# A change to a kernel

A Trainium2 kernel in raw Bass. Each change is traced through the code before it is run; then its result is given, and at the end why.

## The inputs

From the reference program:

~~~python
kernel_name = 'mk_gnn_ffn_d1_gnn_r8_111f4b'
~~~

The reference program's inputs, by name, type and shape:

~~~text
x: float32 [1250, 512]
src: int32 [20000]
dst: int32 [20000]
edge_attr_512: float32 [20000, 512]
L0_gnn_W1: float32 [512, 512]
L0_gnn_b1: float32 [512]
L0_gnn_W2: float32 [512, 512]
L0_gnn_b2: float32 [512]
L0_gnn_gamma: float32 [512]
L0_gnn_beta: float32 [512]
L0_ffn_router_w: float32 [8, 512]
L0_ffn_w_gate: float32 [8, 512, 1024]
L0_ffn_w_up: float32 [8, 512, 1024]
L0_ffn_w_down: float32 [8, 1024, 512]
~~~

## The kernel

This version passes the check below. Parts that the changes do not touch are left out, as marked.

~~~python
from contextlib import ExitStack
import concourse.bass as bass
from concourse import mybir
F32 = mybir.dt.float32
F32R = mybir.dt.float32r
F16 = mybir.dt.float16
I32 = mybir.dt.int32
ALU = mybir.AluOpType
ACT = mybir.ActivationFunctionType
AX = mybir.AxisListType
P = 128
BANK = 512
EPS = 1e-5
FAR = -3.0e38
def gnn_moe_program(nc, x, src, dst, edge_attr, W1, b1, W2, b2, gamma, beta,
                    router_w, w_gate, w_up, w_down, out):
    N, D = x.shape
    E = src.shape[0]
    NX, _, H = w_gate.shape
    NT = -(-N // P)
    LASTN = N - (NT - 1) * P
    NP = NT * P
    KD, KH = D // P, H // P
    J = 4
    STEP = P * J
    NFULL = E // STEP
    TAILP = E - NFULL * STEP
    NSTEP = NFULL + 1
    RING = 5
    ROUNDS = NSTEP // RING
    assert NSTEP % RING == 0 and 0 < TAILP <= P
    SLOTS = (2 * N + NX * P) // P
    SURE = -(-2 * N // P)
    CHUNKS = [(0, BANK), (BANK, BANK), (2 * BANK, NP - 2 * BANK)]
    NC = len(CHUNKS)
    EARLY = CHUNKS[0][1] // P
    LATER = [(EARLY + (NT - EARLY) * m // (KD - 1), EARLY + (NT - EARLY) * (m + 1) // (KD - 1))
             for m in range(KD - 1)]
    TURNED = (3, 4, 7, 2)
    NOWHERE = 2048
    GROUPS = [(0, 3), (3, 6), (6, 9), (9, NT)]
    HALF = NT // 2
    GUC, DC = KD, 2
    PIECE = 2 * H
    SRING = 3
# ... lines 46 to 48 left out
    RROWS = 8
    assert (GUC + DC) % SRING == 0 and PIECE == KH // DC * D
    xn_dram = nc.dram_tensor("xn_rows", [N, D], F32, kind="Internal").ap()
    x2_dram = nc.dram_tensor("x2_rows", [NP, D], F32, kind="Internal").ap()
    sum_dram = nc.dram_tensor("sum_rows", [NP + P, D], F32, kind="Internal").ap()
    with ExitStack() as ctx:
        def sb(name, shape, dt=F32):
            return ctx.enter_context(nc.sbuf_tensor(name, shape, dt))
        def sem(name):
            return ctx.enter_context(nc.semaphore(name))
        KB = 1024
        base = -(-nc.sbuf_base // 64) * 64
        O_XN, O_AGG, O_RAW, O_G = 20 * KB, 40 * KB, 60 * KB, 84 * KB
        ctx.enter_context(nc.sbuf_tensor("arena", [P, 188 * KB + 64], mybir.dt.uint8))
        def at(name, offset, shape, dt=F32):
            return nc.alloc_sbuf_tensor_at(name, [P, *shape], dt, offset=base + offset)
# ... lines 65 to 74 left out
        raw = at("raw", O_RAW, [SRING, PIECE])
# ... lines 76 to 83 left out
        W1_h, W2_h, W2_l = (at(n, O_G + (80 + 8 * i) * KB, [KD, D], F32R)
                            for i, n in enumerate(("W1_h", "W2_h", "W2_l")))
        W1_l = at("W1_l", O_RAW, [KD, D], F32R)
        x2T = at("x2T", O_AGG, [4, KD, P])
        hot = at("hot", O_G + 72 * KB, [2 * NT, P], F16)
        slotE = at("slotE", O_G + 77 * KB, [2 * NT, SLOTS], F16)
        slotB = at("slotB", O_AGG + 8 * KB, [2 * NT, SLOTS], F16)
        slotW = at("slotW", O_AGG + 16 * KB, [2 * NT, 3, SLOTS], F16)
        def pieces(name, *places):
            return [at(f"{name}{i}", O_G + k * KB, [PIECE], F32R) for i, k in enumerate(places)]
# ... lines 94 to 97 left out
        before = sb("before", [P, P], F16)
        ones = sb("ones", [P, P], F16)
        node = sb("node", [P, NP], F16)
# ... lines 101 to 103 left out
        valid = sb("valid", [P, NT])
# ... lines 105 to 124 left out
        L = sb("L", [P, NT, NX])
# ... lines 126 to 130 left out
        M = sb("M", [P, NT, NX], F16)
# ... lines 132 to 134 left out
        w12 = sb("w12", [P, 2, NT])
        wt = sb("wt", [P, 3, NT])
        cnt_i = sb("cnt_i", [P, 2, NX], I32)
        tiles = sb("tiles", [P, NX])
        first = sb("first", [P, NX + 1])
        last_i = sb("last_i", [1, 1], I32)
        cmp7 = sb("cmp7", [1, 2, SLOTS, NX - 1], F16)
        tile_f = sb("tile_f", [1, 3, SLOTS])
        tile_v = sb("tile_v", [1, 3, SLOTS], I32)
# ... lines 144 to 150 left out
        nobody = sb("nobody", [P, 1])
        unused = sb("unused", [P, SLOTS])
        target = sb("target", [P, SLOTS], I32)
        w_rest = sb("w_rest", [P, 2, 2 * NT])
        w_part = sb("w_part", [P, 3, 2 * NT], F16)
        w_sum = sb("w_sum", [P, SLOTS])
        w_slot = sb("w_slot", [P, SLOTS])
        ps = ctx.enter_context(nc.psum_tensor("ps", [P, 8, BANK], F32))
        def sems(names):
            return [sem(n) for n in names.split()]
        s_const, s_padx, s_padids, s_zero, s_fill = sems("s_const s_padx s_padids s_zero s_fill")
        s_xin = [sem(f"s_xin{g}") for g in range(len(GROUPS))]
        s_var, s_std, s_shift, s_xna, s_xnv, s_xnd = sems("s_var s_std s_shift s_xna s_xnv s_xnd")
        s_agg0, s_xnt, s_xntc = sems("s_agg0 s_xnt s_xntc")
        s_ids, s_idf, s_span, s_tps, s_idx, s_spanv = sems("s_ids s_idf s_span s_tps s_idx s_spanv")
        s_vec, s_w12, s_w12h, s_w12l, s_dve = sems("s_vec s_w12 s_w12h s_w12l s_dve")
        s_ea = [sem(f"s_ea{r}") for r in range(RING)]
        s_xg = [sem(f"s_xg{r}") for r in range(RING)]
        s_idxc, s_idxr, s_sum, s_msg, s_step = sems("s_idxc s_idxr s_sum s_msg s_step")
        s_hot, s_seg, s_acc, s_agg = sems("s_hot s_seg s_acc s_agg")
        s_tr, s_trh, s_trl = sems("s_tr s_trh s_trl")
        s_l1, s_u, s_uh, s_ul, s_l2, s_l2c = sems("s_l1 s_u s_uh s_ul s_l2 s_l2c")
# ... lines 173 to 176 left out
        s_d, s_ex, s_M, s_rank = sems("s_d s_ex s_M s_rank")
        s_tab, s_hotr, s_slot, s_sloti = sems("s_tab s_hotr s_slot s_sloti")
# ... lines 179 to 183 left out
        s_target, s_wparts, s_wslot = sems("s_target s_wparts s_wslot")
        block = ctx.enter_context(nc.Block())
        def xrows(ap, a, b):
            return ap[a * P:b * P, :].rearrange("(c p) d -> p c d", p=P)
        def row_tile(n):
            return nc.s_assert_within(n, 0, SLOTS, skip_runtime_bounds_check_because="at most SLOTS tiles")
        def normed(engine, g, b):
            engine.wait_ge(s_xna, g + 1)
            engine.wait_ge(s_xnv, b - (g + 1))
        @block.sync
        def _(sp):
            for g, (a, b) in enumerate(GROUPS):
                if b < NT:
                    sp.dma_start(x_sb[:, a:b, :], xrows(x, a, b)).then_inc(s_xin[g], 16)
                else:
                    sp.wait_ge(s_padx, 1)
                    sp.dma_start(x_sb[0:LASTN, NT - 1, :], x[(NT - 1) * P:N, :]).then_inc(s_xin[g], 16)
            sp.wait_ge(s_ids, 64)
            def load_edges(g, r):
                sp.dma_start(ea[:, r, :, :],
                             edge_attr[bass.ds(g * STEP, STEP), :].rearrange("(p j) d -> p j d", j=J)
                             ).then_inc(s_ea[r], 16)
            AHEAD = 2
            for r in range(RING):
                if r == AHEAD:
                    sp.wait_ge(s_xnd, 16 * len(GROUPS))
                load_edges(r, r)
            with sp.Fori(1, ROUNDS - 1) as i:
                for r in range(RING):
                    g = i * RING + r
                    sp.wait_ge(s_step, g - RING + 1)
                    load_edges(g, r)
            for r in range(RING):
                g = NSTEP - RING + r
                sp.wait_ge(s_step, g - RING + 1)
                if g < NFULL:
                    load_edges(g, r)
                else:
                    sp.dma_start(ea[0:TAILP, r, 0, :], edge_attr[g * STEP:E, :]).then_inc(s_ea[r], 16)
            def load_gu(e, k):
                for half, w in enumerate((w_gate, w_up)):
                    sp.dma_start(raw[:, k % SRING, half * H:(half + 1) * H], w[e, k * P:(k + 1) * P, :]
                                 ).then_inc(s_raw[k % SRING], 16)
            def load_dn(e, c):
                r = (GUC + c) % SRING
                kk = KH // DC
                for half in (0, 1):
                    k0 = c * kk + half * kk // 2
                    sp.dma_start(raw[:, r, half * H:(half + 1) * H].rearrange("p (k d) -> p k d", d=D),
                                 w_down[e, k0 * P:(k0 + kk // 2) * P, :].rearrange("(k p) d -> p k d", p=P)
                                 ).then_inc(s_raw[r], 16)
            sp.wait_ge(s_w12l, 2)
            load_gu(0, 1)
            sp.wait_ge(s_ul, NC * KD)
            load_gu(0, 2)
            sp.wait_ge(s_l1, NC * KD)
            load_gu(0, 0)
            def rest(e):
                sp.wait_ge(s_gul, e * GUC + 1)
                load_gu(e, 3)
                for c in range(DC):
                    sp.wait_ge(s_gul, e * GUC + (c + 2))
                    load_dn(e, c)
            rest(0)
            with sp.Fori(1, NX) as e:
                sp.wait_ge(s_gul, e * GUC)
                load_gu(e, 0)
                for k in (1, 2):
                    sp.wait_ge(s_dnl, e * DC - DC + k)
                    load_gu(e, k)
                rest(e)
            sp.wait_ge(s_all, 1)
            most = N // 16 * 16
            sp.dma_start(out[0:most, :].rearrange("(a r) d -> a (r d)", a=16),
                         sum_dram[0:most, :].rearrange("(a r) d -> a (r d)", a=16)).then_inc(s_outd, 16)
            sp.dma_start(out[most:N, :], sum_dram[most:N, :]).then_inc(s_outd, 16)
            sp.wait_ge(s_outd, 32)
        @block.gpsimd
        def _(pool):
# ... lines 263 to 275 left out
            def gathers(g, count, r, parts=P, width=J):
                pool.tensor_copy(idx[:, r, :], srcT[:, bass.ds(g, 1), :].rearrange("p a j -> p (a j)")
                                 ).then_inc(s_idxc, 1)
                pool.wait_ge(s_idxc, count)
                pool.sem_inc(s_idxr, 1)
                for j in range(width):
                    pool.indirect_dma_start(xg[0:parts, r, j, :], None, xn_dram[:, :],
                                            bass.IndirectOffsetOnAxis(ap=idx[0:parts, r, j:j + 1], axis=0)
                                            ).then_inc(s_xg[r], 16)
# ... lines 285 to 302 left out
            def rows_of(n):
                pool.indirect_dma_start(rows[:, n % RROWS, :], None, x2_dram[:, :],
                                        bass.IndirectOffsetOnAxis(ap=slot_i[:, n:n + 1], axis=0)
                                        ).then_inc(s_rows, 16)
                pool.wait_ge(s_rows, 16 * (n + 1))
                pool.sem_inc(s_rrdy, 1)
            def add_results(n):
                pool.wait_ge(s_ysb, n + 2)
                pool.wait_ge(s_added, 16 * (n + 1))
                pool.indirect_dma_start(sum_dram[:, :], bass.IndirectOffsetOnAxis(ap=target[:, n:n + 1], axis=0),
                                        y_sb[:, :], None, compute_op=ALU.add).then_inc(s_added, 16)
            for n in range(RROWS):
                rows_of(n)
            pool.dma_start(sum_dram[NP:NP + P, :], y_sb[:, :]).then_inc(s_added, 16)
            pool.wait_ge(s_sum0, 32)
            pool.wait_ge(s_target, 1)
            for n in range(SLOTS):
                if n < SURE:
# ... lines 321 to 331 left out
        def _(act):
# ... lines 333 to 340 left out
            for t, v in enumerate((b1, b2, gamma, beta)):
                act.dma_start(vecs[t * KD:(t + 1) * KD, :], v.rearrange("(k p) -> k p", p=P)).then_inc(s_vec, 16)
            act.dma_start(rw[:, :], router_w[:, :]).then_inc(s_vec, 16)
            for g, (a, b) in enumerate(GROUPS):
                act.wait_ge(s_var, g + 1)
# ... lines 346 to 348 left out
                               scale=rstd[:, a:a + 1]).then_inc(s_xna, 1)
                normed(act, g, b)
                if b < NT:
                    act.dma_start(xrows(xn_dram, a, b), xn[:, a:b, :]).then_inc(s_xnd, 16)
                else:
                    act.dma_start(xn_dram[(NT - 1) * P:N, :], xn[0:LASTN, NT - 1, :]).then_inc(s_xnd, 16)
            for i, w in enumerate((W1, W2)):
                act.dma_start(raw[:, i, :].rearrange("p (k d) -> p k d", k=KD), w.rearrange("(k p) d -> p k d", p=P)
                              ).then_inc(s_w12, 16)
            act.wait_ge(s_xnd, 16 * len(GROUPS))
            for g, (a, b) in enumerate(GROUPS):
                act.wait_ge(s_agg0, g + 1)
                for c in range(a, b):
                    act.wait_ge(s_xnt, c + 1)
                    act.copy(xnT[:, c, :, :], ps[:, 2 + c % 2, :].rearrange("p (k n) -> p k n", k=KD)
                             ).then_inc(s_xntc, 1)
            act.wait_ge(s_spanv, 1)
            act.wait_ge(s_w12, 32)
            for i, w in enumerate((W1_h, W2_h)):
                act.copy(w[:, :, :], raw[:, i, :].rearrange("p (k d) -> p k d", k=KD)).then_inc(s_w12h, 1)
            def relu(r, count, width=J):
                act.wait_ge(s_sum, count)
                act.activation(ea[:, r, 0:width, :], ea[:, r, 0:width, :], ACT.Relu).then_inc(s_msg, 1)
            with act.Fori(0, ROUNDS - 1) as i:
                for r in range(RING):
                    relu(r, i * RING + (r + 1))
            for r in range(RING):
                g = NSTEP - RING + r
                relu(r, g + 1, J if g < NFULL else 1)
            def aggregate_high(a, b):
                for c in range(a, b):
                    act.wait_ge(s_tr, c + 1)
                    act.copy(hT_h[:, :, c * P:(c + 1) * P],
                             ps[:, TURNED[c % 4], :].rearrange("p (k n) -> p k n", k=KD)).then_inc(s_trh, 1)
            aggregate_high(0, EARLY)
            for n, (lo, w) in enumerate(CHUNKS):
                for m in range(KD):
# ... lines 386 to 393 left out
                    act.wait_ge(s_u, i + 1)
                    act.copy(uT_h[:, n % 2, m, 0:w], u32[:, i % 2, 0:w]).then_inc(s_uh, 1)
            def part_gu(k, e):
                act.wait_ge(s_raw[k % SRING], 32 * (e * 2 + (k // SRING + 1)))
                act.copy(gu_h[k][:, :], raw[:, k % SRING, :]).then_inc(s_guh, 1)
            act.wait_ge(s_l1, NC * KD)
            for k in range(SRING):
# ... lines 401 to 409 left out
            def token(c):
                act.wait_ge(s_x2t, c + 1)
                act.copy(x2T[:, c % 4, :, :], ps[:, 3 + c % 4, :].rearrange("p (k n) -> p k n", k=KD)
                         ).then_inc(s_x2ca, 1)
# ... lines 414 to 430 left out
            act.wait_ge(s_d, 1)
            act.activation(wt[:, 1, :], wt[:, 0, :], ACT.Exp).then_inc(s_ex, 1)
            def part_dn(c, e):
                r = (GUC + c) % SRING
                act.wait_ge(s_raw[r], 32 * (e * 2 + 2))
                act.copy(dn_h[c][:, :], raw[:, r, :]).then_inc(s_dnh, 1)
            def silu(n):
                act.wait_ge(s_gu, n * GUC + GUC)
                act.activation(hid[:, :], ps[:, 0:2, :].rearrange("p a b -> p (a b)"), ACT.Silu).then_inc(s_sig, 1)
            def rows_high(n):
                act.wait_ge(s_rt, n + 1)
                act.copy(rT_h[:, :, :], ps[:, 7, :].rearrange("p (k n) -> p k n", k=KD)).then_inc(s_rh, 1)
            def hidden_high(n):
                for half in (0, 1):
                    act.wait_ge(s_ht, n * 2 + (half + 1))
                    act.copy(hidT_h[:, half * 4:half * 4 + 4, :],
                             ps[:, 4 + half, :].rearrange("p (k n) -> p k n", k=4)).then_inc(s_hh, 1)
# ... lines 448 to 479 left out
        def _(dve):
            chain = [0]
            def fresh(ins):
                chain[0] += 1
                ins.then_inc(s_dve, 1)
            def settled():
                dve.wait_ge(s_dve, chain[0])
            def link(ins):
                fresh(ins)
                settled()
# ... lines 490 to 499 left out
            def moments(c):
                fresh(dve.bn_stats(stats[:, c, :], x_sb[:, c, :]))
            def variances(a, b):
                settled()
                for c in range(a, b):
                    fresh(dve.bn_aggr(mv[:, c, :], stats[:, c, :]))
                settled()
                return dve.tensor_scalar(mv[:, a:b, 1], mv[:, a:b, 1], EPS, None, ALU.add)
            def shifts(a, b):
                link(dve.reciprocal(rstd[:, a:b], rstd[:, a:b]))
                return dve.scalar_tensor_tensor(out=shift[:, a:b], in0=mv[:, a:b, 0], scalar=-1.0,
                                                in1=rstd[:, a:b], op0=ALU.mult, op1=ALU.mult)
# ... lines 512 to 525 left out
            dve.tensor_reduce(span[:, 0:1], ids_f[:, 1, :], AX.X, ALU.min).then_inc(s_span, 1)
            dve.tensor_reduce(span[:, 1:2], ids_f[:, 1, :], AX.X, ALU.max).then_inc(s_span, 1)
            dve.wait_ge(s_const, 5)
            fresh(dve.tensor_copy(node[:, :], node_i[:, :]))
# ... lines 530 to 538 left out
            link(dve.tensor_copy(span_f[:, :, :], span_v[:, :, :]))
            dve.tensor_scalar(span_v[:, :, :], span_f[:, :, :], float(NT - 1), None, ALU.min).then_inc(s_spanv, 1)
            for g, (a, b) in enumerate(GROUPS):
                normed(dve, g, b)
# ... lines 543 to 551 left out
            def add(r, count, width=J):
                dve.wait_ge(s_ea[r], count * 16)
                dve.wait_ge(s_xg[r], count * 16 * J - 16 * (J - width))
                dve.tensor_tensor(ea[:, r, 0:width, :], ea[:, r, 0:width, :], xg[:, r, 0:width, :], ALU.add
                                  ).then_inc(s_sum, 1)
# ... lines 557 to 560 left out
            def accumulate(u):
                k = dve.snap(behind, min_val=0, max_val=NT - 1)
                dve.wait_ge(s_seg, u * J)
                dve.wait_ge(s_acc, u)
                a = agg[:, bass.ds(k, 1), :].rearrange("p a d -> p (a d)")
                b = ps[:, bass.ds((u + 1) % 2, 1), :].rearrange("p a d -> p (a d)")
                dve.tensor_tensor(a, a, b, ALU.add).then_inc(s_acc, 1)
            def segment(g, width=J):
                lo, hi = (dve.value_load(span_v[0:1, k, bass.ds(g, 1)], min_val=0, max_val=NT - 1) for k in (0, 1))
                with dve.Fori(lo, hi + 1) as k:
                    u = dve.snap(unit, min_val=1, max_val=NSTEP * NT)
                    for j in range(width):
                        dve.wait_ge(s_seg, u * J - (J - 1) + j)
                        dve.tensor_tensor(onehot[:, j, :], node[:, bass.ds(k * P, P)],
                                          dstT[:, bass.ds(g, 1), j].broadcast_to([P, P]), ALU.is_equal
                                          ).then_inc(s_hot, J // width)
                    accumulate(u)
                    dve.reg_mov(behind, k)
                    dve.reg_add(unit, unit, 1)
            dve.wait_ge(s_agg0, len(GROUPS))
            add(0, 1)
            add(1, 1)
            for i, (w, h) in enumerate(((W1_l, W1_h), (W2_l, W2_h))):
                dve.wait_ge(s_w12h, i + 1)
                dve.tensor_tensor(w[:, :, :], raw[:, i, :].rearrange("p (k d) -> p k d", k=KD),
                                  h[:, :, :].bitcast(F32), ALU.subtract).then_inc(s_w12l, 1)
            dve.wait_ge(s_spanv, 1)
            with dve.Fori(0, ROUNDS - 1) as i:
                for r in range(RING):
                    segment(i * RING + r)
                    add((r + 2) % RING, i + 1 + (r + 2) // RING)
            for r in range(RING):
                g = NSTEP - RING + r
                segment(g, J if g < NFULL else 1)
                if r + 2 < RING:
                    add(r + 2, ROUNDS, J if g + 2 < NFULL else 1)
            accumulate(dve.snap(unit, min_val=1, max_val=NSTEP * NT + 1))
            products = dve.snap(unit, min_val=1, max_val=NSTEP * NT + 1)
            dve.wait_ge(s_acc, products + 1)
            dve.sem_inc(s_agg, 1)
            def aggregate_low(a, b):
                for c in range(a, b):
                    dve.wait_ge(s_trh, c + 1)
                    dve.tensor_tensor(hT_l[:, :, c * P:(c + 1) * P],
                                      ps[:, TURNED[c % 4], :].rearrange("p (k n) -> p k n", k=KD),
                                      hT_h[:, :, c * P:(c + 1) * P].bitcast(F32), ALU.subtract).then_inc(s_trl, 1)
            def hidden_low(n):
                lo, w = CHUNKS[n]
                for m in range(KD):
                    i = n * KD + m
                    if n == 0 and m < KD - 1:
                        aggregate_low(*LATER[m])
                    dve.wait_ge(s_uh, i + 1)
                    dve.tensor_tensor(uT_l[:, n % 2, m, 0:w], u32[:, i % 2, 0:w],
                                      uT_h[:, n % 2, m, 0:w].bitcast(F32), ALU.subtract).then_inc(s_ul, 1)
            def second(n):
                lo, w = CHUNKS[n]
                for m in range(KD):
                    i = n * KD + m
                    dve.wait_ge(s_l2, i + 1)
                    def tiles_of(a):
                        return a.rearrange("p (c n) -> p c n", n=P)
                    dve.scalar_tensor_tensor(out=tiles_of(oT[:, m, lo:lo + w]), in0=tiles_of(ps[:, i % 2, 0:w]),
                                             scalar=vecT[:, 1, m:m + 1], in1=xnT[:, lo // P:(lo + w) // P, m, :],
                                             op0=ALU.add, op1=ALU.add).then_inc(s_l2c, 1)
                    dve.wait_ge(s_l2c, i + 1)
                    fresh(dve.bn_stats(bst[:, m, n, :], oT[:, m, lo:min(lo + w, N)]))
            aggregate_low(0, EARLY)
            hidden_low(0)
            for n in range(1, NC):
                hidden_low(n)
                second(n - 1)
            second(NC - 1)
            settled()
            for m in range(KD):
                fresh(dve.bn_aggr(bmv[:, m, :], bst[:, m, :, :].rearrange("p n s -> p (n s)")))
            settled()
            dve.tensor_scalar(bmv[:, :, 1], bmv[:, :, 1], EPS, None, ALU.add).then_inc(s_bvar, 1)
            dve.wait_ge(s_bstd, 1)
            link(dve.reciprocal(bsc[:, 0, :], bsc[:, 0, :]))
            link(dve.tensor_tensor(bsc[:, 1, :], bsc[:, 0, :], vecT[:, 2, :], ALU.mult))
            link(dve.tensor_tensor(bsc[:, 0, :], bmv[:, :, 0], bsc[:, 1, :], ALU.mult))
            dve.tensor_tensor(bsc[:, 2, :], vecT[:, 3, :], bsc[:, 0, :], ALU.subtract).then_inc(s_bsc, 1)
            dve.wait_ge(s_bsc, 1)
            for half in (0, 1):
                cols = slice(half * HALF * P, (half + 1) * HALF * P)
                for m in range(KD // 2, KD):
                    dve.tensor_scalar(oT[:, m, cols], oT[:, m, cols], bsc[:, 1, m:m + 1], bsc[:, 2, m:m + 1],
                                      ALU.mult, ALU.add).then_inc(s_bnd, 1)
            for half in (0, 1):
                a, b = half * HALF, (half + 1) * HALF
# ... lines 652 to 660 left out
            for c in X2_DVE:
                dve.tensor_scalar(xn[:, c, :], x_sb[:, c, :], rstd[:, c:c + 1], shift[:, c:c + 1],
                                  ALU.mult, ALU.add).then_inc(s_x2v, 1)
            for c in X2T_DVE:
                dve.wait_ge(s_x2t, c + 1)
                dve.tensor_copy(x2T[:, c % 4, :, :], ps[:, 3 + c % 4, :].rearrange("p (k n) -> p k n", k=KD)
                                ).then_inc(s_x2cv, 1)
            def part_gu(k, e):
                dve.wait_ge(s_guh, e * GUC + (k + 1))
                dve.tensor_tensor(gu_l[k][:, :], raw[:, k % SRING, :], gu_h[k][:, :].bitcast(F32),
                                  ALU.subtract).then_inc(s_gul, 1)
            part_gu(0, 0)
            def spread(v):
                return v.unsqueeze(2).broadcast_to([P, NT, NX])
# ... lines 675 to 677 left out
            for k, (logit, mask) in enumerate(((L, M1), (L2, M2))):
# ... lines 679 to 683 left out
                if k == 0:
                    link(dve.scalar_tensor_tensor(out=L2[:, :, :], in0=M1[:, :, :], scalar=FAR, in1=L[:, :, :],
                                                  op0=ALU.mult, op1=ALU.add))
            dve.tensor_tensor(wt[:, 0, :], v12[:, 1, :], v12[:, 0, :], ALU.subtract).then_inc(s_d, 1)
            fresh(dve.tensor_tensor(M1[:, :, :], M1[:, :, :], spread(valid[:, :]), ALU.mult))
            fresh(dve.tensor_tensor(M2[:, :, :], M2[:, :, :], spread(valid[:, :]), ALU.mult))
            settled()
            dve.tensor_tensor(M[:, :, :], M1[:, :, :], M2[:, :, :], ALU.add).then_inc(s_M, 1)
            part_gu(1, 0)
            dve.wait_ge(s_ex, 1)
            link(dve.tensor_scalar(wt[:, 2, :], wt[:, 1, :], 1.0, None, ALU.add))
            link(dve.reciprocal(w12[:, 0, :], wt[:, 2, :]))
            link(dve.tensor_tensor(w12[:, 1, :], wt[:, 1, :], w12[:, 0, :], ALU.mult))
            link(dve.tensor_tensor(w12[:, :, :], w12[:, :, :], valid[:, :].unsqueeze(1).broadcast_to([P, 2, NT]),
                                   ALU.mult))
            w_all = w12[:, :, :].rearrange("p k c -> p (k c)")
            link(dve.tensor_copy(w_part[:, 0, :], w_all))
            link(dve.tensor_tensor(w_rest[:, 0, :], w_all, w_part[:, 0, :], ALU.subtract))
            link(dve.tensor_scalar(w_part[:, 1, :], w_rest[:, 0, :], 2048.0, None, ALU.mult))
            link(dve.scalar_tensor_tensor(out=w_rest[:, 1, :], in0=w_rest[:, 0, :], scalar=2048.0,
                                          in1=w_part[:, 1, :], op0=ALU.mult, op1=ALU.subtract))
            fresh(dve.tensor_scalar(w_part[:, 2, :], w_rest[:, 1, :], 2048.0, None, ALU.mult))
            dve.wait_ge(s_rank, 1)
            link(dve.tensor_reduce(cnt[:, :], ps[:, 1, 0:NT * NX].rearrange("p (c e) -> p e c", e=NX), AX.X, ALU.add))
            link(dve.tensor_scalar(cnt_i[:, 0, :], cnt[:, :], float(P - 1), None, ALU.add))
            link(dve.tensor_scalar(cnt_i[:, 1, :], cnt_i[:, 0, :], 7, None, ALU.arith_shift_right))
            link(dve.tensor_scalar(tiles[:, :], cnt_i[:, 1, :], 1.0, None, ALU.max))
            for e in range(NX):
# ... lines 712 to 734 left out
                settled()
                dve.tensor_tensor(hot[:, part, :], node[:, 0:P].unsqueeze(1).broadcast_to([P, NT, P]),
                                  ps_f[:, 0, part].unsqueeze(2).broadcast_to([P, NT, P]), ALU.is_equal
                                  ).then_inc(s_hotr, 1)
            dve.wait_ge(s_slot, 1)
            dve.tensor_scalar(slot_i[:, 0:SLOTS], ps[:, 2, 0:SLOTS], -1.0, 0.0, ALU.add, ALU.max).then_inc(s_sloti, 1)
            for i in range(3):
                dve.tensor_tensor(slotW[:, :, i, :], slotE[:, :, :],
                                  w_part[:, i, :].unsqueeze(2).broadcast_to([P, 2 * NT, SLOTS]), ALU.mult
                                  ).then_inc(s_wparts, 1)
            link(dve.tensor_scalar(unused[:, :], ps[:, 2, 0:SLOTS], 0.0, nobody[:, :], ALU.is_equal, ALU.mult))
            dve.scalar_tensor_tensor(out=target[:, :], in0=ps[:, 2, 0:SLOTS], scalar=-1.0, in1=unused[:, :],
                                     op0=ALU.add, op1=ALU.add).then_inc(s_target, 1)
            part_gu(2, 0)
            starts = first[0:1, 1:NX].unsqueeze(1).broadcast_to([1, SLOTS, NX - 1])
            fresh(dve.tensor_tensor(cmp7[:, 0, :, :], node[0:1, 0:SLOTS].unsqueeze(2).broadcast_to([1, SLOTS, NX - 1]),
                                    starts, ALU.is_ge))
            fresh(dve.tensor_tensor(cmp7[:, 1, :, :],
                                    node[0:1, 1:SLOTS + 1].unsqueeze(2).broadcast_to([1, SLOTS, NX - 1]),
                                    starts, ALU.is_equal))
            settled()
            fresh(dve.tensor_reduce(tile_f[:, 0:2, :], cmp7[:, :, :, :], AX.X, ALU.add))
            fresh(dve.tensor_scalar(tile_f[:, 2, :], node[0:1, 0:SLOTS], first[0:1, NX:NX + 1], None, ALU.is_lt))
            settled()
            fresh(dve.tensor_copy(tile_v[:, :, :], tile_f[:, :, :]))
            fresh(dve.tensor_scalar(last_i[:, :], first[0:1, NX:NX + 1], -1.0, None, ALU.add))
            settled()
            dve.sem_inc(s_tab, 1)
            def part_dn(c, e):
                dve.wait_ge(s_dnh, e * DC + (c + 1))
                dve.tensor_tensor(dn_l[c][:, :], raw[:, (GUC + c) % SRING, :], dn_h[c][:, :].bitcast(F32),
                                  ALU.subtract).then_inc(s_dnl, 1)
            def row_copy(n):
                if not isinstance(n, int) or n:
                    dve.wait_ge(s_rt, n)
                dve.wait_ge(s_rrdy, n + 1)
                dve.tensor_scalar(row_cur[:, :], rows[:, bass.ds(n % RROWS, 1), :].rearrange("p a d -> p (a d)"),
                                  1.0, None, ALU.mult).then_inc(s_rcur, 1)
            def rows_low(n):
                dve.wait_ge(s_rh, n + 1)
                dve.tensor_tensor(rT_l[:, :, :], ps[:, 7, :].rearrange("p (k n) -> p k n", k=KD),
                                  rT_h[:, :, :].bitcast(F32), ALU.subtract).then_inc(s_rl, 1)
            def multiply(n):
                dve.wait_ge(s_sig, n + 1)
                dve.tensor_tensor(hid[:, :], hid[:, :], ps[:, 2:4, :].rearrange("p a b -> p (a b)"), ALU.mult
                                  ).then_inc(s_hid, 1)
            def hidden_low_part(n):
                for half in (0, 1):
                    dve.wait_ge(s_hh, n * 2 + (half + 1))
                    a = slice(half * 4, half * 4 + 4)
                    dve.tensor_tensor(hidT_l[:, a, :], ps[:, 4 + half, :].rearrange("p (k n) -> p k n", k=4),
                                      hidT_h[:, a, :].bitcast(F32), ALU.subtract).then_inc(s_hl, 1)
            def result(n):
                dve.wait_ge(s_added, n * 16 + 16)
                dve.wait_ge(s_y, n * DC + DC)
                dve.tensor_scalar(y_sb[:, :], ps[:, 6, :], w_slot[:, bass.ds(n, 1)], None, ALU.mult
                                  ).then_inc(s_ysb, 1)
            row_copy(0)
            rows_low(0)
            part_gu(3, 0)
            row_copy(1)
            dve.wait_ge(s_wslot, 1)
            link(dve.tensor_copy(w_slot[:, :], ps[:, 6, 2 * SLOTS:3 * SLOTS]))
            for i in (1, 0):
                link(dve.scalar_tensor_tensor(out=w_sum[:, :] if i else w_slot[:, :],
                                              in0=w_slot[:, :] if i else w_sum[:, :], scalar=1.0 / 2048,
                                              in1=ps[:, 6, i * SLOTS:(i + 1) * SLOTS], op0=ALU.mult, op1=ALU.add))
            dve.sem_inc(s_ysb, 1)
# ... lines 803 to 831 left out
        def _(pe):
            def turn(bank, c0, source, parts=P):
                cols = source.shape[-1]
                return pe.transpose(ps[0:cols, bank, c0:c0 + parts], source, ident[0:parts, 0:parts])
            def three(outs, left, right, first, last):
                lh, ll = left
                for o, (rh, rl) in zip(outs, right):
                    pe.matmul(o, lh, rh, start=first, stop=False, skip_group_check=True)
                for o, (rh, rl) in zip(outs, right):
                    pe.matmul(o, lh, rl, start=False, stop=False, skip_group_check=True)
                for o, (rh, rl) in zip(outs, right):
                    ins = pe.matmul(o, ll, rh, start=False, stop=last, skip_group_check=True)
                return ins
# ... lines 845 to 853 left out
            last.then_inc(s_tps, 1)
            pe.wait_ge(s_vec, 80)
            turn(7, 0, vecs[:, :], 4 * KD)
            for k in range(KD):
# ... lines 858 to 870 left out
            def segment(g, r, count, width=J):
                lo, hi = (pe.value_load(span_v[0:1, k, bass.ds(g, 1)], min_val=0, max_val=NT - 1) for k in (0, 1))
                with pe.Fori(lo, hi + 1) as k:
                    u = pe.snap(unit, min_val=1, max_val=NSTEP * NT)
                    pe.wait_ge(s_msg, count)
                    pe.wait_ge(s_acc, u)
                    acc = ps[:, bass.ds(u % 2, 1), :].rearrange("p a d -> p (a d)")
                    parts = P if width == J else TAILP
                    for j in range(width):
                        pe.wait_ge(s_hot, u * J - (J - 1) + j)
                        pe.matmul(acc, onehot[0:parts, j, :], ea[0:parts, r, j, :], start=(j == 0),
                                  stop=(j == width - 1)).then_inc(s_seg, J // width)
                    pe.reg_add(unit, unit, 1)
                pe.matmul(ps[:, 2, 0:1], ident[:, :], ident[:, 0:1], start=True, stop=True).then_inc(s_step, 1)
            pe.wait_ge(s_spanv, 1)
            with pe.Fori(0, ROUNDS - 1) as i:
                for r in range(RING):
# ... lines 888 to 891 left out
            def turn_aggregate(a, b):
                for c in range(a, b):
                    if c >= 4:
                        pe.wait_ge(s_trl, c - 3)
                    for k in range(KD):
                        last = turn(TURNED[c % 4], k * P, agg[:, c, k * P:(k + 1) * P])
                    last.then_inc(s_tr, 1)
            pe.wait_ge(s_agg, 1)
            turn_aggregate(0, EARLY)
            pe.wait_ge(s_w12l, 2)
            def first_layer(n):
                lo, w = CHUNKS[n]
                pe.wait_ge(s_trl, (lo + w) // P)
                for m in range(KD):
                    i = n * KD + m
                    if i >= 2:
                        pe.wait_ge(s_u, i - 1)
                    for k in range(KD):
                        cols = slice(m * P, (m + 1) * P)
                        last = three([ps[:, 5 + i % 2, 0:w]], (W1_h[:, k, cols], W1_l[:, k, cols]),
                                     [(hT_h[:, k, lo:lo + w], hT_l[:, k, lo:lo + w])], k == 0, k == KD - 1)
                    last.then_inc(s_l1, 1)
                    if n == 0 and m < KD - 1:
                        turn_aggregate(*LATER[m])
            def second_layer(n):
                lo, w = CHUNKS[n]
                pe.wait_ge(s_ul, (n + 1) * KD)
                for m in range(KD):
                    i = n * KD + m
                    if i >= 2:
                        pe.wait_ge(s_l2c, i - 1)
                    cols = slice(m * P, (m + 1) * P)
                    for k in range(KD):
                        last = three([ps[:, i % 2, 0:w]], (W2_h[:, k, cols], W2_l[:, k, cols]),
                                     [(uT_h[:, n % 2, k, 0:w], uT_l[:, n % 2, k, 0:w])], k == 0, k == KD - 1)
                    last.then_inc(s_l2, 1)
            first_layer(0)
            for n in range(1, NC):
                first_layer(n)
                second_layer(n - 1)
            second_layer(NC - 1)
            for c in range(NT):
                if c % HALF == 0:
                    pe.wait_ge(s_bna, (c // HALF + 1) * KD // 2)
                    pe.wait_ge(s_bnd, (c // HALF + 1) * KD // 2)
                if c >= 2:
# ... lines 938 to 941 left out
            def turn_token(c):
                if c in X2_DVE:
                    pe.wait_ge(s_x2v, c - X2_DVE[0] + 1)
                else:
                    pe.wait_ge(s_x2a, c + 1 if c < HALF else c + 1 - len(X2_DVE))
                for k in range(KD):
                    last = turn(3 + c % 4, k * P, xn[:, c, k * P:(k + 1) * P])
                last.then_inc(s_x2t, 1)
            LEAD = 2
# ... lines 951 to 976 left out
            def turn_rows(n):
                pe.wait_ge(s_rcur, n + 1)
                for k in range(KD):
                    last = turn(7, k * P, row_cur[:, k * P:(k + 1) * P])
                last.then_inc(s_rt, 1)
            def gate_up(n, e):
                pe.wait_ge(s_rl, n + 1)
                for k in range(KD):
                    pe.wait_ge(s_gul, e * GUC + (k + 1))
                    halves = [slice(b * BANK, (b + 1) * BANK) for b in range(PIECE // BANK)]
                    three([ps[:, b, :] for b in range(PIECE // BANK)], (rT_h[:, k, :], rT_l[:, k, :]),
                          [(gu_h[k][:, a], gu_l[k][:, a]) for a in halves], k == 0, k == KD - 1).then_inc(s_gu, 1)
            def turn_hidden(n):
                pe.wait_ge(s_hid, n + 1)
                for half in (0, 1):
                    for k in range(4):
                        a = (half * 4 + k) * P
                        last = turn(4 + half, k * P, hid[:, a:a + P])
                    last.then_inc(s_ht, 1)
            def down(n, e):
                pe.wait_ge(s_ysb, n + 1)
                kk = KH // DC
                for c in range(DC):
                    pe.wait_ge(s_dnl, e * DC + (c + 1))
                    pe.wait_ge(s_hl, n * 2 + (c + 1))
                    for i in range(kk):
                        k = c * kk + i
                        a = slice(i * D, (i + 1) * D)
                        last = three([ps[:, 6, :]], (hidT_h[:, k, :], hidT_l[:, k, :]),
                                     [(dn_h[c][:, a], dn_l[c][:, a])], k == 0, k == KH - 1)
                    last.then_inc(s_y, 1)
            def expert_of(n):
                return pe.value_load(tile_v[0:1, 0, bass.ds(n, 1)], min_val=0, max_val=NX - 1)
# ... lines 1010 to 1027 left out
_INS = ['x', 'src', 'dst', 'edge_attr_512', 'L0_gnn_W1', 'L0_gnn_b1', 'L0_gnn_W2', 'L0_gnn_b2', 'L0_gnn_gamma',
        'L0_gnn_beta', 'L0_ffn_router_w', 'L0_ffn_w_gate', 'L0_ffn_w_up', 'L0_ffn_w_down']
def kernel(**inputs):
# ... lines 1031 to 1036 left out
    for name in _INS:
        a = _np.ascontiguousarray(inputs[name])
        arrays[f"in_{name}_dram"] = a
        args.append(nc.dram_tensor(f"in_{name}_dram", a.shape, _mybir.dt.from_np(a.dtype), kind="ExternalInput").ap())
    out = nc.dram_tensor("out_0_dram", inputs["x"].shape, _mybir.dt.from_np(_np.dtype("float32")),
# ... lines 1042 to 1046 left out
~~~

## The check

Each version is built for the chip and then run in the instruction-level simulator with its race detector on. The run must end, and the outputs must be finite and agree with the reference within bounds. A version can fail by a data race, a semaphore race, a deadlock, NaN or inf, wrong values, a read of memory that it has not written, or a refusal by the build. The simulator fills memory that was never written with NaN and refuses most reads of bytes that still belong to an earlier tile. The race detector takes semaphore waits and drains, with what follows from them, as order. Queue order serves between TensorE's matmuls and transposes, except in the row-tile case below; on another engine it does not order a compute instruction's write after an earlier compute instruction's read, whatever the distance. It also counts as data races, when nothing orders them, two engines on one PSUM bank and 32-partition quadrant, reads included; two matmuls from different row tiles of one tiling mode into one bank and quadrant; and two Pool instructions in which different Q7 cores both read or both write the same 16 partitions, the cores being counted from each operand's start partition. A wait on an engine's compute instruction covers its earlier compute instructions. Most reads of SBUF or PSUM bytes last written under another tensor's name are refused, padding included.

## Change 1, to the kernel above

~~~diff
--- before.py
+++ after.py
@@ -163,7 +163,8 @@
         s_var, s_std, s_shift, s_xna, s_xnv, s_xnd = sems("s_var s_std s_shift s_xna s_xnv s_xnd")
         s_agg0, s_xnt, s_xntc = sems("s_agg0 s_xnt s_xntc")
         s_ids, s_idf, s_span, s_tps, s_idx, s_spanv = sems("s_ids s_idf s_span s_tps s_idx s_spanv")
-        s_vec, s_w12, s_w12h, s_w12l, s_dve = sems("s_vec s_w12 s_w12h s_w12l s_dve")
+        s_vec, s_w12h, s_w12l, s_dve = sems("s_vec s_w12h s_w12l s_dve")
+        s_w12 = [sem(f"s_w{i}") for i in (1, 2)]
         s_ea = [sem(f"s_ea{r}") for r in range(RING)]
         s_xg = [sem(f"s_xg{r}") for r in range(RING)]
         s_idxc, s_idxr, s_sum, s_msg, s_step = sems("s_idxc s_idxr s_sum s_msg s_step")
@@ -220,6 +221,9 @@
                     load_edges(g, r)
                 else:
                     sp.dma_start(ea[0:TAILP, r, 0, :], edge_attr[g * STEP:E, :]).then_inc(s_ea[r], 16)
+            for i, w in enumerate((W1, W2)):
+                sp.dma_start(raw[:, i, :].rearrange("p (k d) -> p k d", k=KD), w.rearrange("(k p) d -> p k d", p=P)
+                             ).then_inc(s_w12[i], 16)
             def load_gu(e, k):
                 for half, w in enumerate((w_gate, w_up)):
                     sp.dma_start(raw[:, k % SRING, half * H:(half + 1) * H], w[e, k * P:(k + 1) * P, :]
@@ -352,9 +356,6 @@
                     act.dma_start(xrows(xn_dram, a, b), xn[:, a:b, :]).then_inc(s_xnd, 16)
                 else:
                     act.dma_start(xn_dram[(NT - 1) * P:N, :], xn[0:LASTN, NT - 1, :]).then_inc(s_xnd, 16)
-            for i, w in enumerate((W1, W2)):
-                act.dma_start(raw[:, i, :].rearrange("p (k d) -> p k d", k=KD), w.rearrange("(k p) d -> p k d", p=P)
-                              ).then_inc(s_w12, 16)
             act.wait_ge(s_xnd, 16 * len(GROUPS))
             for g, (a, b) in enumerate(GROUPS):
                 act.wait_ge(s_agg0, g + 1)
@@ -362,10 +363,6 @@
                     act.wait_ge(s_xnt, c + 1)
                     act.copy(xnT[:, c, :, :], ps[:, 2 + c % 2, :].rearrange("p (k n) -> p k n", k=KD)
                              ).then_inc(s_xntc, 1)
-            act.wait_ge(s_spanv, 1)
-            act.wait_ge(s_w12, 32)
-            for i, w in enumerate((W1_h, W2_h)):
-                act.copy(w[:, :, :], raw[:, i, :].rearrange("p (k d) -> p k d", k=KD)).then_inc(s_w12h, 1)
             def relu(r, count, width=J):
                 act.wait_ge(s_sum, count)
                 act.activation(ea[:, r, 0:width, :], ea[:, r, 0:width, :], ACT.Relu).then_inc(s_msg, 1)
@@ -375,6 +372,9 @@
             for r in range(RING):
                 g = NSTEP - RING + r
                 relu(r, g + 1, J if g < NFULL else 1)
+            for i, w in enumerate((W1_h, W2_h)):
+                act.wait_ge(s_w12[i], 16)
+                act.copy(w[:, :, :], raw[:, i, :].rearrange("p (k d) -> p k d", k=KD)).then_inc(s_w12h, 1)
             def aggregate_high(a, b):
                 for c in range(a, b):
                     act.wait_ge(s_tr, c + 1)
@@ -580,17 +580,20 @@
             dve.wait_ge(s_agg0, len(GROUPS))
             add(0, 1)
             add(1, 1)
-            for i, (w, h) in enumerate(((W1_l, W1_h), (W2_l, W2_h))):
-                dve.wait_ge(s_w12h, i + 1)
-                dve.tensor_tensor(w[:, :, :], raw[:, i, :].rearrange("p (k d) -> p k d", k=KD),
-                                  h[:, :, :].bitcast(F32), ALU.subtract).then_inc(s_w12l, 1)
             dve.wait_ge(s_spanv, 1)
             with dve.Fori(0, ROUNDS - 1) as i:
                 for r in range(RING):
                     segment(i * RING + r)
                     add((r + 2) % RING, i + 1 + (r + 2) // RING)
+            def split_low(i):
+                w, h = ((W1_l, W1_h), (W2_l, W2_h))[i]
+                dve.wait_ge(s_w12h, i + 1)
+                dve.tensor_tensor(w[:, :, :], raw[:, i, :].rearrange("p (k d) -> p k d", k=KD),
+                                  h[:, :, :].bitcast(F32), ALU.subtract).then_inc(s_w12l, 1)
             for r in range(RING):
                 g = NSTEP - RING + r
+                if g == NFULL:
+                    split_low(0)
                 segment(g, J if g < NFULL else 1)
                 if r + 2 < RING:
                     add(r + 2, ROUNDS, J if g + 2 < NFULL else 1)
@@ -627,6 +630,7 @@
                     fresh(dve.bn_stats(bst[:, m, n, :], oT[:, m, lo:min(lo + w, N)]))
             aggregate_low(0, EARLY)
             hidden_low(0)
+            split_low(1)
             for n in range(1, NC):
                 hidden_low(n)
                 second(n - 1)
@@ -690,19 +694,6 @@
             settled()
             dve.tensor_tensor(M[:, :, :], M1[:, :, :], M2[:, :, :], ALU.add).then_inc(s_M, 1)
             part_gu(1, 0)
-            dve.wait_ge(s_ex, 1)
-            link(dve.tensor_scalar(wt[:, 2, :], wt[:, 1, :], 1.0, None, ALU.add))
-            link(dve.reciprocal(w12[:, 0, :], wt[:, 2, :]))
-            link(dve.tensor_tensor(w12[:, 1, :], wt[:, 1, :], w12[:, 0, :], ALU.mult))
-            link(dve.tensor_tensor(w12[:, :, :], w12[:, :, :], valid[:, :].unsqueeze(1).broadcast_to([P, 2, NT]),
-                                   ALU.mult))
-            w_all = w12[:, :, :].rearrange("p k c -> p (k c)")
-            link(dve.tensor_copy(w_part[:, 0, :], w_all))
-            link(dve.tensor_tensor(w_rest[:, 0, :], w_all, w_part[:, 0, :], ALU.subtract))
-            link(dve.tensor_scalar(w_part[:, 1, :], w_rest[:, 0, :], 2048.0, None, ALU.mult))
-            link(dve.scalar_tensor_tensor(out=w_rest[:, 1, :], in0=w_rest[:, 0, :], scalar=2048.0,
-                                          in1=w_part[:, 1, :], op0=ALU.mult, op1=ALU.subtract))
-            fresh(dve.tensor_scalar(w_part[:, 2, :], w_rest[:, 1, :], 2048.0, None, ALU.mult))
             dve.wait_ge(s_rank, 1)
             link(dve.tensor_reduce(cnt[:, :], ps[:, 1, 0:NT * NX].rearrange("p (c e) -> p e c", e=NX), AX.X, ALU.add))
             link(dve.tensor_scalar(cnt_i[:, 0, :], cnt[:, :], float(P - 1), None, ALU.add))
@@ -738,28 +729,7 @@
                                   ).then_inc(s_hotr, 1)
             dve.wait_ge(s_slot, 1)
             dve.tensor_scalar(slot_i[:, 0:SLOTS], ps[:, 2, 0:SLOTS], -1.0, 0.0, ALU.add, ALU.max).then_inc(s_sloti, 1)
-            for i in range(3):
-                dve.tensor_tensor(slotW[:, :, i, :], slotE[:, :, :],
-                                  w_part[:, i, :].unsqueeze(2).broadcast_to([P, 2 * NT, SLOTS]), ALU.mult
-                                  ).then_inc(s_wparts, 1)
-            link(dve.tensor_scalar(unused[:, :], ps[:, 2, 0:SLOTS], 0.0, nobody[:, :], ALU.is_equal, ALU.mult))
-            dve.scalar_tensor_tensor(out=target[:, :], in0=ps[:, 2, 0:SLOTS], scalar=-1.0, in1=unused[:, :],
-                                     op0=ALU.add, op1=ALU.add).then_inc(s_target, 1)
             part_gu(2, 0)
-            starts = first[0:1, 1:NX].unsqueeze(1).broadcast_to([1, SLOTS, NX - 1])
-            fresh(dve.tensor_tensor(cmp7[:, 0, :, :], node[0:1, 0:SLOTS].unsqueeze(2).broadcast_to([1, SLOTS, NX - 1]),
-                                    starts, ALU.is_ge))
-            fresh(dve.tensor_tensor(cmp7[:, 1, :, :],
-                                    node[0:1, 1:SLOTS + 1].unsqueeze(2).broadcast_to([1, SLOTS, NX - 1]),
-                                    starts, ALU.is_equal))
-            settled()
-            fresh(dve.tensor_reduce(tile_f[:, 0:2, :], cmp7[:, :, :, :], AX.X, ALU.add))
-            fresh(dve.tensor_scalar(tile_f[:, 2, :], node[0:1, 0:SLOTS], first[0:1, NX:NX + 1], None, ALU.is_lt))
-            settled()
-            fresh(dve.tensor_copy(tile_v[:, :, :], tile_f[:, :, :]))
-            fresh(dve.tensor_scalar(last_i[:, :], first[0:1, NX:NX + 1], -1.0, None, ALU.add))
-            settled()
-            dve.sem_inc(s_tab, 1)
             def part_dn(c, e):
                 dve.wait_ge(s_dnh, e * DC + (c + 1))
                 dve.tensor_tensor(dn_l[c][:, :], raw[:, (GUC + c) % SRING, :], dn_h[c][:, :].bitcast(F32),
@@ -790,9 +760,43 @@
                 dve.tensor_scalar(y_sb[:, :], ps[:, 6, :], w_slot[:, bass.ds(n, 1)], None, ALU.mult
                                   ).then_inc(s_ysb, 1)
             row_copy(0)
+            dve.wait_ge(s_ex, 1)
+            link(dve.tensor_scalar(wt[:, 2, :], wt[:, 1, :], 1.0, None, ALU.add))
+            link(dve.reciprocal(w12[:, 0, :], wt[:, 2, :]))
+            link(dve.tensor_tensor(w12[:, 1, :], wt[:, 1, :], w12[:, 0, :], ALU.mult))
+            link(dve.tensor_tensor(w12[:, :, :], w12[:, :, :], valid[:, :].unsqueeze(1).broadcast_to([P, 2, NT]),
+                                   ALU.mult))
+            w_all = w12[:, :, :].rearrange("p k c -> p (k c)")
+            link(dve.tensor_copy(w_part[:, 0, :], w_all))
+            link(dve.tensor_tensor(w_rest[:, 0, :], w_all, w_part[:, 0, :], ALU.subtract))
+            link(dve.tensor_scalar(w_part[:, 1, :], w_rest[:, 0, :], 2048.0, None, ALU.mult))
+            link(dve.scalar_tensor_tensor(out=w_rest[:, 1, :], in0=w_rest[:, 0, :], scalar=2048.0,
+                                          in1=w_part[:, 1, :], op0=ALU.mult, op1=ALU.subtract))
+            link(dve.tensor_scalar(w_part[:, 2, :], w_rest[:, 1, :], 2048.0, None, ALU.mult))
             rows_low(0)
             part_gu(3, 0)
             row_copy(1)
+            for i in range(3):
+                dve.tensor_tensor(slotW[:, :, i, :], slotE[:, :, :],
+                                  w_part[:, i, :].unsqueeze(2).broadcast_to([P, 2 * NT, SLOTS]), ALU.mult
+                                  ).then_inc(s_wparts, 1)
+            link(dve.tensor_scalar(unused[:, :], ps[:, 2, 0:SLOTS], 0.0, nobody[:, :], ALU.is_equal, ALU.mult))
+            dve.scalar_tensor_tensor(out=target[:, :], in0=ps[:, 2, 0:SLOTS], scalar=-1.0, in1=unused[:, :],
+                                     op0=ALU.add, op1=ALU.add).then_inc(s_target, 1)
+            starts = first[0:1, 1:NX].unsqueeze(1).broadcast_to([1, SLOTS, NX - 1])
+            fresh(dve.tensor_tensor(cmp7[:, 0, :, :], node[0:1, 0:SLOTS].unsqueeze(2).broadcast_to([1, SLOTS, NX - 1]),
+                                    starts, ALU.is_ge))
+            fresh(dve.tensor_tensor(cmp7[:, 1, :, :],
+                                    node[0:1, 1:SLOTS + 1].unsqueeze(2).broadcast_to([1, SLOTS, NX - 1]),
+                                    starts, ALU.is_equal))
+            settled()
+            fresh(dve.tensor_reduce(tile_f[:, 0:2, :], cmp7[:, :, :, :], AX.X, ALU.add))
+            fresh(dve.tensor_scalar(tile_f[:, 2, :], node[0:1, 0:SLOTS], first[0:1, NX:NX + 1], None, ALU.is_lt))
+            settled()
+            fresh(dve.tensor_copy(tile_v[:, :, :], tile_f[:, :, :]))
+            fresh(dve.tensor_scalar(last_i[:, :], first[0:1, NX:NX + 1], -1.0, None, ALU.add))
+            settled()
+            dve.sem_inc(s_tab, 1)
             dve.wait_ge(s_wslot, 1)
             link(dve.tensor_copy(w_slot[:, :], ps[:, 6, 2 * SLOTS:3 * SLOTS]))
             for i in (1, 0):
@@ -898,7 +902,7 @@
                     last.then_inc(s_tr, 1)
             pe.wait_ge(s_agg, 1)
             turn_aggregate(0, EARLY)
-            pe.wait_ge(s_w12l, 2)
+            pe.wait_ge(s_w12l, 1)
             def first_layer(n):
                 lo, w = CHUNKS[n]
                 pe.wait_ge(s_trl, (lo + w) // P)
@@ -928,6 +932,8 @@
             first_layer(0)
             for n in range(1, NC):
                 first_layer(n)
+                if n == 1:
+                    pe.wait_ge(s_w12l, 2)
                 second_layer(n - 1)
             second_layer(NC - 1)
             for c in range(NT):
~~~

### Trace

1. The diff, in its order.
- Semaphores: `s_w12` becomes a list of two, `s_w1` and `s_w2`.
- SP: the W1/W2 loads into `raw[:, 0]` and `raw[:, 1]` now follow the last edge load.
- ACT: the two loads go. The waits on `s_spanv` and `s_w12` go, and the W1_h/W2_h copies move behind the last relu.
- DVE: `split_low(0)` runs before the last `segment`, `split_low(1)` after `hidden_low(0)`.
- DVE: the w12/w_part chain moves behind `row_copy(0)`, its last op now `link`.
- DVE: slotW (`s_wparts`), unused/target (`s_target`, PSUM bank 2) and the tables (`s_tab`) move behind `row_copy(1)`.
- PE: the wait before `first_layer` drops to `s_w12l` 1; `s_w12l` 2 is awaited before `second_layer(0)`.

2. Sizes. `PIECE == KH // DC * D` with PIECE = 2H gives H/256·D = 2H, so D = 512 and KD = 4. `hid` is copied from `ps[:, 0:2, :]`, so H = 1024, PIECE = 2048 and PIECE // BANK = 4. `agg` takes 40 to 60 KB, consistent with NT = 10.

3. Does `s_w12` carry correct counts? Each of `s_w12[0]` and `s_w12[1]` receives one DMA of 16, and ACT waits 16 on each. The Trainium skill's DMA page says that only the full 16 means all data has landed, and that DMAs sharing a semaphore can mix their partial increments. One semaphore per load is sound here.

4. Can `split_low(0)` block the edge pipeline? It stands at r = 4, g = NSTEP-1, and needs `s_w12h` 1. ACT reaches that copy after its last relu, which needs `s_sum` = NSTEP. DVE issues the add for g = NSTEP-1 at r = 2 (`r + 2 < RING`), before r = 4. The W1 load needs SP past `s_step >= NSTEP-5`, that is, PE finished with segment NSTEP-6, whose one-hots DVE issued long before. No cycle.

5. Was the removed `act.wait_ge(s_spanv, 1)` needed by the copies? ACT now copies after `s_sum` reaches NSTEP. DVE's later adds come after `dve.wait_ge(s_spanv, 1)`, so the order follows transitively. The relus of steps 0 and 1 touch only `ea`, after their adds. Closed.

6. Is `raw` kept intact until the splits? `load_gu(0, 1)` waits `s_w12l` 2, so raw[1] holds W2 until `split_low(1)` has read it. raw[0] is overlaid by `W1_l` and refilled only after `s_l1` reaches NC·KD. `split_low(0)` writes over raw[0] in place, element on element, after ACT's read (`s_w12h` 1). Closed by those waits.

7. Does `split_low(1)` come before its consumer? `first_layer(1)` needs LATER's turns and `s_u`; those need DVE in `hidden_low(0)` and perhaps `hidden_low(1)`. `split_low(1)` between them needs only `s_w12h` 2, which ACT gives before `aggregate_high`. PE then waits `s_w12l` 2 before `second_layer(0)`. No cycle, and W2_l is written before its first read.

8. The w_part chain. `s_ex` comes from ACT's Exp of `wt[:, 0]`, which depends on `s_d`, still raised earlier. The counts after `s_rank` read `ps[:, 1]` and `M`, not w12. `link` on the last part settles it before slotW reads it. Closed for operands.

9. Moved read of PSUM bank 2. Formerly `unused` and `target` read `ps[:, 2, 0:SLOTS]` before `row_copy(0)` and `rows_low(0)`. Now the order on DVE is: slot_i, part_gu(2,0), row_copy(0), w_part chain, rows_low(0) raising `s_rl` to 1, part_gu(3,0) raising `s_gul` to 4, row_copy(1), three slotW products, then `unused` and `target` reading bank 2. Who writes bank 2 next?

10. `gate_up(0, e)` on PE writes `[ps[:, b, :] for b in range(PIECE // BANK)]`, banks 0 to 3, with `start` on k = 0. Its printed waits are `pe.wait_ge(s_rl, n + 1)`, so 1, and `s_gul` of 1 to 4 for expert 0. All are raised by DVE before the reads of step 9. The first matmul into bank 2 needs only `s_rl` 1 and `s_gul` 1, both met while DVE is still going to part_gu(3,0) and row_copy(1).

11. Does row_copy(1) hold anything back? It waits `s_rt` 1, raised by `turn_rows(0)`, which precedes gate_up(0) because rows_low(0) needs that transpose. It therefore does not make PE wait. The slot values, up to SLOTS columns over the partitions, would be overwritten by up-projection values; `target` would then be built from those, and the two engines share bank 2 in every quadrant. The PSUM page states that TensorE writing and VectorE reading one bank × quadrant together is a collision that hardware does not arbitrate.

12. What unseen line could order it? The PE lines between `LEAD = 2` and `turn_rows`, and those after `expert_of`, are left out. A PE wait on `s_tab` or `s_target` between turn_rows(0) and gate_up(0) would close it. A wait on `s_wparts` 3 there would not: the third slotW increment comes before the two bank-2 reads. If instead the weight products precede turn_rows(0), `s_wparts` waits on slotW, slotW waits on row_copy(1), row_copy(1) on `s_rt` 1, and the result is a hang. The printed lines show neither.

13. Remaining consumers. Pool waits `s_target` after eight `rows_of`, which need `s_sloti` only; row_copy(0) and row_copy(1) need `s_rrdy` 1 and 2, so Pool is not in a cycle. slotE at O_G + 77 KB is now read after part_gu(3,0); whether a gate or down piece covers it rests on places in lines left out.

14. Weighing. The W1/W2 half of the change holds. In the routing half, `s_rl` formerly also stood for "bank 2 has been read", and the reads now follow that increment, leaving PE's first gate/up products unordered with the reads for `unused` and `target`. Forecast: a data race on PSUM bank 2; second, a hang over `s_wparts` if the hidden PE order puts the weight products before the first row turn.

Verdict before the run: it fails with a data race (chance of passing: 13 in 100).

### Result

The version failed with a data race.

~~~text
PsumBankConflict: PSUM bank conflict (core 0): DVE READ(ps) and the earlier PE WRITE(ps) both use PSUM bank 2, partitions 0-31, and nothing orders them: the earlier instruction is PE instruction #790 and engine DVE is only synchronized with PE instructions through #771.
Prior Instruction I-4314 :  PE Matmult out=[dt.float32@ps_set+1024:[[4096, 128], [1, 512]]] in=[dt.float32r@gu_l1_85_set+1024:[[2048, 128], [1, 512]], dt.float32r@rT_h_51_set+128:[[512, 128], [1, 128]]] start_tensor_calc=False stop_tensor_calc=False tile_size=(128, 128) tile_position=(0, 0) 
Current Instruction I-2797 : DVE TensorScalarPtr out=[dt.float32@unused_set:[[27, 128], [1, 27]]] in=[dt.float32@ps_set+1024:[[4096, 128], [1, 27]], 0, dt.float32@nobody_set:[[1, 128], [1, 1]]] op0=AluOpType.is_equal reverse0=False op1=AluOpType.mult reverse1=False apply_transpose=False is_tensor_scalar_addr=False is_scalar_tensor_tensor=False is_tensor_tensor_scan=False negate_second_output=False  update:S[s_dve]++1
~~~

## Trying a fix

Steps 9 to 11 found it: PE #790 is gate_up(0)'s k = 1 write of bank 2, DVE's read is `unused`, and #771 fits the last transpose behind `s_rt` 1. Both bank-2 reads must precede `rows_low(0)`, whose `s_rl` increment releases PE.

~~~diff
--- before.py
+++ after.py
@@ -774,4 +774,7 @@
                                           in1=w_part[:, 1, :], op0=ALU.mult, op1=ALU.subtract))
             link(dve.tensor_scalar(w_part[:, 2, :], w_rest[:, 1, :], 2048.0, None, ALU.mult))
+            link(dve.tensor_scalar(unused[:, :], ps[:, 2, 0:SLOTS], 0.0, nobody[:, :], ALU.is_equal, ALU.mult))
+            dve.scalar_tensor_tensor(out=target[:, :], in0=ps[:, 2, 0:SLOTS], scalar=-1.0, in1=unused[:, :],
+                                     op0=ALU.add, op1=ALU.add).then_inc(s_target, 1)
             rows_low(0)
             part_gu(3, 0)
@@ -781,7 +784,4 @@
                                   w_part[:, i, :].unsqueeze(2).broadcast_to([P, 2 * NT, SLOTS]), ALU.mult
                                   ).then_inc(s_wparts, 1)
-            link(dve.tensor_scalar(unused[:, :], ps[:, 2, 0:SLOTS], 0.0, nobody[:, :], ALU.is_equal, ALU.mult))
-            dve.scalar_tensor_tensor(out=target[:, :], in0=ps[:, 2, 0:SLOTS], scalar=-1.0, in1=unused[:, :],
-                                     op0=ALU.add, op1=ALU.add).then_inc(s_target, 1)
             starts = first[0:1, 1:NX].unsqueeze(1).broadcast_to([1, SLOTS, NX - 1])
             fresh(dve.tensor_tensor(cmp7[:, 0, :, :], node[0:1, 0:SLOTS].unsqueeze(2).broadcast_to([1, SLOTS, NX - 1]),
~~~

PE's first gate/up product waits `s_rl` 1, and that increment now follows both reads on DVE, so the wait covers them. The moved lines wait only on `s_dve`, counts stay equal, and `target` still needs only bank 2, `nobody` and `unused`. The remaining risk is `slotE` and `slotW`: the slotW products still run after `part_gu(3, 0)`, and a piece written by ACT may cover their bytes in left-out lines. A pass is likelier than not. Chance of passing: 77 in 100.

The patched version passed the check.

The run confirms the repair in the simulator; it was not run on a chip. The patch cures the fault and adds no wait. It gives up only the place of `unused` and `target` behind `row_copy(1)`; the slotW products and tables stay there. "Must precede `rows_low(0)`" is too strong: a PE wait on `s_target` before `gate_up(0, e)` would also order the reads. The forecast's slotE and slotW risk rested on left-out lines.

## Why change 1 failed

The rule that decides is the check's: two engines on one PSUM bank and quadrant need an order made by waits or drains, and a wait on an engine's compute instruction covers its earlier compute instructions. Before the change both reads stood after the slotW products, ahead of `rows_low(0)`, so `gate_up`'s wait on `s_rl` covered them.

The fault is real for a chip. The Trainium skill's PSUM page says that TensorE writing and VectorE reading one bank and quadrant at once raises an error and can return wrong data; even without overlap in time, `target` could be built from projection values (not run).

The trace in hindsight. The forecast was right, and steps 9 to 11 decided it. The failing run settles step 12's doubt: no left-out wait ordered PE's bank-2 product with the reads. The hang of steps 12 and 14 is settled too: PE passed the first row turn, and the patched version keeps slotW after `row_copy(1)` and ends. Step 8's "read `ps[:, 1]` and `M`" is unsupported for `M`: the printed reduce after `s_rank` reads only `ps[:, 1, 0:NT * NX]`, and further reads may be among the lines left out. Step 13's "need `s_sloti` only" is unsupported: no printed line waits on `s_sloti`, and `rows_of` also waits on `s_rows`, which its own gathers raise. Step 13's doubt about slotE rested on left-out lines; the pass clears it for the simulator.

To carry over. When a read of a PSUM bank is moved later on its engine, find the next access to that bank and quadrant that must be ordered after it, a write or another engine's read, and the increment that access waits on. Check that this increment is on a compute instruction or a drain of the reading engine and that the moved read still stands before it, or that other waits or drains order the two.
